# A change to a kernel

A Trainium2 kernel in Tile for eight cores. Each change is traced through the code before it is run; then its result is given, and at the end why.

## The inputs

From the reference program:

~~~python
kernel_name = 'mk_cond_seq_d2_seqx_r2_972a48'
~~~

The reference program's inputs, by name, type and shape, before any split over the cores:

~~~text
x: bfloat16 [8, 512, 512]
cond_256: bfloat16 [8, 128]
L0_cond_attn_gamma_w: bfloat16 [512, 128]
L0_cond_attn_beta_w: bfloat16 [512, 128]
L0_cond_W_q: bfloat16 [512, 512]
L0_cond_W_k: bfloat16 [512, 512]
L0_cond_W_v: bfloat16 [512, 512]
L0_cond_W_o: bfloat16 [512, 512]
L0_cond_attn_alpha_w: bfloat16 [512, 128]
L0_cond_ffn_gamma_w: bfloat16 [512, 128]
L0_cond_ffn_beta_w: bfloat16 [512, 128]
L0_cond_gate_w: bfloat16 [2048, 512]
L0_cond_hidden_w: bfloat16 [2048, 512]
L0_cond_out_w: bfloat16 [512, 2048]
L0_cond_out_b: bfloat16 [512]
L0_cond_ffn_alpha_w: bfloat16 [512, 128]
L1_cond_norm_w: bfloat16 [512, 128]
L1_cond_up_w: bfloat16 [4096, 512]
L1_cond_down_w: bfloat16 [512, 2048]
~~~

## The kernel

This version passes the check below. Lines that stand in the diff are not repeated here, as marked.

~~~python
from concourse import mybir
import concourse.bass as bass
from concourse.masks import make_identity
AF = mybir.ActivationFunctionType
ALU = mybir.AluOpType
AX = mybir.AxisListType
ET = mybir.EngineType
BF = mybir.dt.bfloat16
F16 = mybir.dt.float16
F32 = mybir.dt.float32
def input_shard_spec():
    return {
        "x": (("core_a", "core_b", "hbm"), None, None),
        "cond_256": (("core_a", "core_b", "hbm"), None),
    }
def kernel(tc, ins, outs):
    nc = tc.nc
    P = 128
    SC = float((16 / 512) ** 0.5)
    x = ins["x"]
    cond = ins["cond_256"]
    out = outs[0]
    from contextlib import ExitStack
    with ExitStack() as es:
# ... lines 25 to 44 stand in the diff
        load_mod("L0_cond_attn_beta_w")
        def wtile(key, rows):
            return wp.tile([P, 4, rows], BF, name="w_" + key)
        wA = wp.tile([P, 4, 4, 512], BF, tag="wA", name="wA")
        WqT, WkT, WvT, WoT = (wA[:, i] for i in range(4))
        gT = wtile("gate", 2048)
        hT_w = wtile("hid", 2048)
        upT = wtile("up", 4096)
        outT = wp.tile([P, 16, 512], BF, name="w_out")
        dnT = wp.tile([P, 16, 512], BF, name="w_dn")
# ... lines 55 to 62 stand in the diff
            return f
        def thunk_cols(dst, key, c0, n):
# ... lines 65 to 99 stand in the diff
                nc.vector.tensor_scalar(out=cv[:, 16:20], in0=pc[:, 0:4], scalar1=1.0, scalar2=None, op0=ALU.add)
            else:
# ... lines 102 to 302 stand in the diff
            for t in range(4):
                cc.remote_dma_broadcast_einops(every[t], mine[:, t, :], remote_sem=sems[t], repeat="R p f -> S p R f")
            for t in range(4):
                cc.wait_inc(sems[t], 16, acquire=[every[t]])
        for t in range(4):
            nc.sync.dma_start(out=out[:, t * 128:(t + 1) * 128, :].rearrange("r p d -> p r d"), in_=every[t])
~~~

## The check

Each version is built for the chip and then run in the instruction-level simulator with its race detector on. The run must end, and the outputs must be finite and agree with the reference within bounds. A version can fail by a data race, a semaphore race, a deadlock, NaN or inf, wrong values, a read of memory that it has not written, or a refusal by the build. The simulator fills memory that was never written with NaN and refuses most reads of bytes that still belong to an earlier tile. Tile gives a tile its slot at its first write; tiles of one tag take their slots in the order in which the code first writes them, while other ready work may be reordered; a deadlock over slots is found when the kernel is built.

## Change 1, to the kernel above

~~~diff
--- before.py
+++ after.py
@@ -25,20 +25,20 @@
         wp = es.enter_context(tc.sbuf_pool(name="wp", bufs=1))
         sp = es.enter_context(tc.sbuf_pool(name="sp", bufs=1))
         rp = es.enter_context(tc.sbuf_pool(name="rp", bufs=2))
-        pp = es.enter_context(tc.sbuf_pool(name="pp", bufs=3))
-        ps_s = es.enter_context(tc.psum_pool(name="ps_s", bufs=3))
+        pp = es.enter_context(tc.sbuf_pool(name="pp", bufs=4))
+        ps_s = es.enter_context(tc.psum_pool(name="ps_s", bufs=2))
         ps_o = es.enter_context(tc.psum_pool(name="ps_o", bufs=1))
         ps_t = es.enter_context(tc.psum_pool(name="ps_t", bufs=1))
-        ps_m = es.enter_context(tc.psum_pool(name="ps_m", bufs=3))
-        es.enter_context(tc.manual_schedule(engines={ET.SP}))
+        ps_m = es.enter_context(tc.psum_pool(name="ps_m", bufs=2))
+        es.enter_context(tc.manual_schedule())
         xs = sp.tile([P, 4, 512], BF, name="xs")
         tT = sp.tile([P, 1], BF, name="tT")
-        nc.scalar.dma_start(out=xs[:], in_=x[0].rearrange("(t p) d -> p t d", p=P))
         nc.scalar.dma_start(out=tT[:], in_=cond.rearrange("b c -> c b"))
+        nc.sync.dma_start(out=xs[:], in_=x[0].rearrange("(t p) d -> p t d", p=P))
         outb = sp.tile([P, 512], BF, name="outb")
         modw = {}
         def load_mod(key):
-            t = sp.tile([P, 512], BF, tag="modw", bufs=4, name="mw_" + key)
+            t = sp.tile([P, 512], BF, name="mw_" + key)
             nc.sync.dma_start_transpose(out=t[:].rearrange("p (a r) -> p a r", a=1), in_=ins[key][:, :])
             modw[key] = t
         load_mod("L0_cond_attn_gamma_w")
@@ -55,8 +55,6 @@
         nc.sync.dma_start_transpose(out=WqT, in_=ins["L0_cond_W_q"][:, :])
         nc.sync.dma_start_transpose(out=WkT, in_=ins["L0_cond_W_k"][:, :])
         nc.sync.dma_start_transpose(out=WvT, in_=ins["L0_cond_W_v"][:, :])
-        nc.sync.dma_start_transpose(out=WoT, in_=ins["L0_cond_W_o"][:, :])
-        load_mod("L0_cond_attn_alpha_w")
         def thunk_rows(dst, key, r0, n):
             def f():
                 nc.sync.dma_start_transpose(out=dst[:, :, r0:r0 + n], in_=ins[key][r0:r0 + n, :])
@@ -65,35 +63,44 @@
             def f():
                 nc.sync.dma_start_transpose(out=dst[:, c0:c0 + n, :], in_=ins[key][:, c0 * 128:(c0 + n) * 128])
             return f
-        queue = []
-        queue.append(lambda: [load_mod(k) for k in ("L0_cond_ffn_gamma_w", "L0_cond_ffn_beta_w", "L0_cond_ffn_alpha_w", "L1_cond_norm_w")])
+        def mods(*keys):
+            return lambda: [load_mod(k) for k in keys]
+        load = {}
+        def when(n, *fs):
+            load.setdefault(n, []).extend(fs)
+        G = lambda r, n: thunk_rows(gT, "L0_cond_gate_w", r, n)
+        H = lambda r, n: thunk_rows(hT_w, "L0_cond_hidden_w", r, n)
+        U = lambda r, n: thunk_rows(upT, "L1_cond_up_w", r, n)
+        when(-1, mods("L0_cond_attn_alpha_w"), lambda: nc.sync.dma_start_transpose(out=WoT, in_=ins["L0_cond_W_o"][:, :]), G(0, 512))
+        when(3, mods("L0_cond_ffn_gamma_w", "L0_cond_ffn_beta_w"))
+        when(5, H(0, 512))
+        when(9, G(512, 512))
+        when(13, H(512, 512))
+        when(17, G(1024, 512))
+        when(19, H(1024, 512))
+        when(21, G(1536, 512))
+        when(23, H(1536, 512))
+        when(31, mods("L0_cond_ffn_alpha_w", "L1_cond_norm_w"), thunk_cols(outT, "L0_cond_out_w", 0, 8), thunk_cols(outT, "L0_cond_out_w", 8, 8))
+        when(32, thunk_cols(dnT, "L1_cond_down_w", 0, 8), thunk_cols(dnT, "L1_cond_down_w", 8, 8))
         for i in range(4):
-            queue.append(thunk_rows(gT, "L0_cond_gate_w", i * 512, 512))
-            queue.append(thunk_rows(hT_w, "L0_cond_hidden_w", i * 512, 512))
-        for i in range(4):
-            queue.append(thunk_cols(outT, "L0_cond_out_w", i * 4, 4))
-        for i in range(8):
-            queue.append(thunk_rows(upT, "L1_cond_up_w", (i // 2) * 512 + (i % 2) * 2048, 512))
-        for i in range(4):
-            queue.append(thunk_cols(dnT, "L1_cond_down_w", i * 4, 4))
-        def pop(n):
-            for _ in range(n):
-                if queue:
-                    queue.pop(0)()
+            when(33, U(2048 + i * 512, 512), U(i * 512, 512))
+        mhalf = sp.tile([P, 4], F32, name="mhalf")
+        nc.gpsimd.memset(mhalf[:], -0.5)
         ident = sp.tile([P, P], F16, name="ident")
         make_identity(nc, ident[:])
-        mhalf = sp.tile([P, 4], F32, name="mhalf")
-        nc.gpsimd.memset(mhalf[:], -0.5)
         ones_f = sp.tile([P, P], F32, name="ones_f")
         nc.gpsimd.memset(ones_f[:], 1.0)
         m1536 = sp.tile([P, 1], F32, name="m1536")
         nc.gpsimd.memset(m1536[:], -1536.0)
         trep = sp.tile([P, P], BF, name="trep")
-        nc.vector.tensor_scalar(out=trep[:], in0=ones_f[:], scalar1=tT[:, 0:1], scalar2=None, op0=ALU.mult)
         nc.gpsimd.dma_start(out=outb[:], in_=ins["L0_cond_out_b"].rearrange("(a d) -> a d", a=1).broadcast_to([P, 512]))
+        def mm_tile(name):
+            return ps_m.tile([P, 512], F32, tag="mm", name=name)
+        def pair_tile(name):
+            return ps_s.tile([P, 2, 512], F32, tag="s", name=name)
         cv = sp.tile([P, 20], F32, name="cv")
         def modvec(i, key):
-            pc = ps_m.tile([P, 512], F32, tag="mm", name="pc")
+            pc = mm_tile("pc")
             for c in range(4):
                 nc.tensor.matmul(pc[:, c:c + 1], lhsT=modw[key][:, c * 128:(c + 1) * 128], rhs=tT[:, 0:1], start=True, stop=True)
             if i == 4:
@@ -102,201 +109,370 @@
                 nc.vector.tensor_copy(cv[:, 4 * i:4 * i + 4], pc[:, 0:4])
         def alphavec(key, name):
             a = sp.tile([P, 512], F32, name=name)
-            pc = ps_m.tile([P, 512], F32, tag="mm", name="pca")
+            pc = mm_tile("pca")
             nc.tensor.matmul(pc[:], lhsT=trep[:], rhs=modw[key][:], start=True, stop=True)
-            nc.scalar.copy(a[:], pc[:])
+            nc.vector.tensor_copy(a[:], pc[:])
             return a
-        def rstd_of(src, name):
+        h1T = sp.tile([P, 4, 512], F16, tag="hT", name="h1T")
+        xn0 = sp.tile([P, 4, 512], F16, tag="V", name="xn0")
+        ss0 = sp.tile([P, 8], F32, name="ss0")
+        for t in range(4):
             junk = rp.tile([P, 512], BF, tag="junk", name="junk")
-            ss = rp.tile([P, 2], F32, tag="ss", bufs=4, name="ss")
-            nc.scalar.activation(out=junk[:], in_=src, func=AF.Square, accum_out=ss[:, 0:1])
-            nc.gpsimd.tensor_scalar(out=ss[:, 1:2], in0=ss[:, 0:1], scalar1=1.0 / 512, scalar2=1e-6, op0=ALU.mult, op1=ALU.add)
-            rs = rp.tile([P, 1], F32, tag="rs", bufs=4, name="rs")
-            nc.gpsimd.tensor_tensor(out=rs[:], in0=ss[:, 1:2], in1=mhalf[:, 0:1], op=ALU.pow)
-            return rs
-        def norm_T(src_of, tiles, dst, col0, gcol, bcol):
-            n = len(tiles)
-            for i, t in enumerate(tiles):
-                rs = rstd_of(src_of(t), "n")
-                xn = rp.tile([P, 512], F16, tag="xn", name="xn")
-                nc.vector.tensor_scalar(out=xn[:], in0=src_of(t), scalar1=rs[:, 0:1], scalar2=None, op0=ALU.mult)
-                pt = ps_t.tile([P, 4, 128], F16, tag="pt", name="pt")
-                for c in range(4):
-                    nc.tensor.transpose(out=pt[:, c, :], in_=xn[:, c * 128:(c + 1) * 128], identity=ident[:])
-                for c in range(4):
-                    o = dst[:, c, col0 + i * 128:col0 + (i + 1) * 128]
-                    if bcol is None:
-                        nc.scalar.activation(out=o, in_=pt[:, c, :], func=AF.Copy, scale=cv[:, gcol + c:gcol + c + 1])
-                    else:
-                        nc.scalar.activation(out=o, in_=pt[:, c, :], func=AF.Identity, scale=cv[:, gcol + c:gcol + c + 1], bias=cv[:, bcol + c:bcol + c + 1])
+            if t % 2 == 0:
+                nc.scalar.activation(out=junk[:], in_=xs[:, t, :], func=AF.Square, accum_out=ss0[:, t:t + 1])
+            else:
+                nc.vector.tensor_tensor_reduce(out=junk[:], in0=xs[:, t, :], in1=xs[:, t, :], scale=1.0, scalar=0.0, op0=ALU.mult, op1=ALU.add, accum_out=ss0[:, t:t + 1])
+        nc.gpsimd.tensor_scalar(out=ss0[:, 4:8], in0=ss0[:, 0:4], scalar1=1.0 / 512, scalar2=1e-6, op0=ALU.mult, op1=ALU.add)
+        rs0 = sp.tile([P, 4], F32, name="rs0")
+        nc.gpsimd.tensor_tensor(out=rs0[:], in0=ss0[:, 4:8], in1=mhalf[:], op=ALU.pow)
+        nc.vector.tensor_scalar(out=trep[:], in0=ones_f[:], scalar1=tT[:, 0:1], scalar2=None, op0=ALU.mult)
         modvec(0, "L0_cond_attn_gamma_w")
         modvec(1, "L0_cond_attn_beta_w")
-        h1T = sp.tile([P, 4, 512], F16, tag="hT", name="h1T")
-        norm_T(lambda t: xs[:, t, :], range(4), h1T, 0, 0, 4)
+        for t in range(4):
+            if t == 3:
+                nc.scalar.activation(out=xn0[:, t, :], in_=xs[:, t, :], func=AF.Copy, scale=rs0[:, t:t + 1])
+            else:
+                nc.vector.tensor_scalar(out=xn0[:, t, :], in0=xs[:, t, :], scalar1=rs0[:, t:t + 1], scalar2=None, op0=ALU.mult)
+        for c2 in range(2):
+            ptp = pair_tile("pt0")
+            for c in (2 * c2, 2 * c2 + 1):
+                pt = ptp[:, c % 2, :].bitcast(F16)
+                for t in range(4):
+                    nc.tensor.transpose(out=pt[:, t * 128:(t + 1) * 128], in_=xn0[:, t, c * 128:(c + 1) * 128], identity=ident[:])
+                src = pt[:, 0:512]
+                if c % 2 == 0:
+                    nc.scalar.activation(out=h1T[:, c, :], in_=src, func=AF.Identity, scale=cv[:, c:c + 1], bias=cv[:, 4 + c:5 + c])
+                else:
+                    nc.vector.tensor_scalar(out=h1T[:, c, :], in0=src, scalar1=cv[:, c:c + 1], scalar2=cv[:, 4 + c:5 + c], op0=ALU.mult, op1=ALU.add)
+        for f in load[-1]:
+            f()
+        tab = {}
+        def at(n, kind, fn):
+            tab.setdefault((n, kind), []).append(fn)
         QT = sp.tile([P, 4, 512], F16, name="QT")
         KT = sp.tile([P, 4, 512], F16, name="KT")
         V = sp.tile([P, 4, 512], F16, tag="V", name="V")
-        def proj_q(g):
-            p = ps_m.tile([P, 512], F32, tag="mm", name="pq")
-            for c in range(4):
-                nc.tensor.matmul(p[:], lhsT=WqT[:, c, g * 128:(g + 1) * 128], rhs=h1T[:, c, :], start=c == 0, stop=c == 3)
-            nc.scalar.activation(out=QT[:, g, :], in_=p[:], func=AF.Copy, scale=SC)
-        def proj_k(g):
-            p = ps_m.tile([P, 512], F32, tag="mm", name="pk")
-            for c in range(4):
-                nc.tensor.matmul(p[:], lhsT=WkT[:, c, g * 128:(g + 1) * 128], rhs=h1T[:, c, :], start=c == 0, stop=c == 3)
-            nc.scalar.copy(KT[:, g, :], p[:])
-        def proj_v(t):
-            p = ps_m.tile([P, 512], F32, tag="mm", name="pv")
-            for c in range(4):
-                nc.tensor.matmul(p[:], lhsT=h1T[:, c, t * 128:(t + 1) * 128], rhs=WvT[:, c, :], start=c == 0, stop=c == 3)
-            nc.vector.tensor_copy(V[:, t, :], p[:])
+        st = {}
+        def proj(n, kind, g, evac):
+            def pe():
+                p = st[kind, g] = mm_tile("p" + kind)
+                for c in range(4):
+                    if kind == "v":
+                        nc.tensor.matmul(p[:], lhsT=h1T[:, c, g * 128:(g + 1) * 128], rhs=WvT[:, c, :], start=c == 0, stop=c == 3)
+                    else:
+                        W = WqT if kind == "q" else WkT
+                        nc.tensor.matmul(p[:], lhsT=W[:, c, g * 128:(g + 1) * 128], rhs=h1T[:, c, :], start=c == 0, stop=c == 3)
+            def ev():
+                p = st.pop((kind, g))
+                if kind == "q":
+                    nc.scalar.activation(out=QT[:, g, :], in_=p[:], func=AF.Copy, scale=SC)
+                else:
+                    d = KT if kind == "k" else V
+                    (nc.scalar.copy if evac == "act" else nc.vector.tensor_copy)(d[:, g, :], p[:])
+            if n is None:
+                pe()
+                ev()
+            else:
+                at(n, "pe", pe)
+                at(n + 1, "act" if kind == "q" else evac, ev)
+        proj(None, "q", 0, "act")
+        proj(None, "k", 0, "dve")
+        proj(0, "q", 1, "act")
+        proj(0, "k", 1, "dve")
+        proj(1, "v", 0, "dve")
+        proj(2, "q", 2, "act")
+        proj(2, "k", 2, "dve")
+        proj(3, "v", 1, "dve")
+        proj(4, "q", 3, "act")
+        proj(4, "k", 3, "dve")
+        proj(5, "v", 2, "dve")
+        proj(6, "v", 3, "dve")
         x1 = sp.tile([P, 4, 512], F32, name="x1")
         x2 = x1
         h2T = sp.tile([P, 4, 512], F16, name="h2T")
-        woF = sp.tile([P, 4, 512], F16, name="woF")
-        def attn_group(qt, g, rsum):
-            nm = rp.tile([P, 4], F32, tag="nm", bufs=4, name="nm")
-            pr = pp.tile([P, 4, 512], F16, tag="pr", name="pr")
-            for j in range(4):
-                s = ps_s.tile([P, 512], F32, tag="s", name="s")
-                nc.tensor.matmul(s[:], lhsT=QT[32 * j:32 * j + 32, g, qt * 128:(qt + 1) * 128], rhs=KT[32 * j:32 * j + 32, g, :], start=True, stop=True)
-                nc.vector.tensor_reduce(out=nm[:, j:j + 1], in_=s[:], axis=AX.X, op=ALU.max, negate=True)
-                nc.scalar.activation(out=pr[:, j, :], in_=s[:], func=AF.Exp, bias=nm[:, j:j + 1], scale=1.0, accum_out=rsum[:, 4 * g + j:4 * g + j + 1])
-            pT = pp.tile([P, 16, 128], F16, tag="pT", name="pT")
-            nc.sync.dma_start_transpose(out=pT[:], in_=pr[:].rearrange("p a b -> p (a b)"))
-            return pT
-        def av_group(po, g, pT):
-            for j in range(4):
-                h = 4 * g + j
-                for kt in range(4):
-                    nc.tensor.matmul(po[:, h * 32:(h + 1) * 32], lhsT=pT[:, j * 4 + kt, :], rhs=V[:, kt, h * 32:(h + 1) * 32], start=kt == 0, stop=kt == 3)
-        def attn_finish(qt, po, rsum):
-            rec = rp.tile([P, 16], F32, tag="rec", name="rec")
-            nc.vector.reciprocal(rec[:], rsum[:])
-            o = rp.tile([P, 512], F16, tag="xn", name="osb")
-            nc.vector.tensor_tensor(out=o[:].rearrange("p (h d) -> p h d", h=16), in0=po[:].rearrange("p (h d) -> p h d", h=16),
-                                    in1=rec[:].rearrange("p (h a) -> p h a", a=1).broadcast_to([P, 16, 32]), op=ALU.mult)
-            pt = ps_t.tile([P, 4, 128], F16, tag="pt", name="pto")
-            for c in range(4):
-                nc.tensor.transpose(out=pt[:, c, :], in_=o[:, c * 128:(c + 1) * 128], identity=ident[:])
-            oT = rp.tile([P, 4, 128], F16, tag="oT", name="oT")
-            nc.scalar.copy(oT[:], pt[:])
-            py = ps_m.tile([P, 512], F32, tag="mm", name="py")
-            for c in range(4):
-                nc.tensor.matmul(py[:], lhsT=oT[:, c, :], rhs=woF[:, c, :], start=c == 0, stop=c == 3)
-            nc.vector.tensor_tensor(out=x1[:, qt, :], in0=py[:], in1=xs[:, qt, :], op=ALU.add)
-        for g in range(4):
-            proj_q(g)
-            proj_k(g)
-        for t in range(4):
-            proj_v(t)
-        pop(1)
-        for qt in range(4):
-            rsum = rp.tile([P, 16], F32, tag="rsum", name="rsum")
-            po = ps_o.tile([P, 512], F32, tag="po", name="po")
-            for g in range(4):
-                pT = attn_group(qt, g, rsum)
-                av_group(po, g, pT)
-                pop(1 if qt < 3 else 2)
-            if qt == 0:
-                a_bc = alphavec("L0_cond_attn_alpha_w", "a_bc")
+        h3T = sp.tile([P, 4, 512], F16, tag="hT", name="h3T")
+        bc = {}
+        fb = sp.tile([P, 512], F32, name="fb")
+        at(8, "pe", lambda: bc.update(a=alphavec("L0_cond_attn_alpha_w", "a_bc")))
+        def ffmods():
+            modvec(2, "L0_cond_ffn_gamma_w")
+            modvec(3, "L0_cond_ffn_beta_w")
+        at(13, "pe", ffmods)
+        def late_mods():
+            bc.update(f=alphavec("L0_cond_ffn_alpha_w", "f_bc"))
+            modvec(4, "L1_cond_norm_w")
+            nc.gpsimd.tensor_tensor(out=fb[:], in0=outb[:], in1=bc["f"][:], op=ALU.mult)
+            nc.gpsimd.tensor_scalar(out=bc["f"][:], in0=bc["f"][:], scalar1=0.5, scalar2=None, op0=ALU.mult)
+        at(45, "pe", late_mods)
+        def add_fb(t):
+            return lambda: nc.gpsimd.tensor_tensor(out=x1[:, t, :], in0=x1[:, t, :], in1=fb[:], op=ALU.add)
+        for t in range(4):
+            at(46 + t, "dve", add_fb(t))
+        rsums = {}
+        pos = {}
+        pTs = {}
+        prs = {}
+        def s_pair(n):
+            i, half = n // 2, n % 2
+            qt, g = i // 4, i % 4
+            if half == 0:
+                prs[i] = pp.tile([P, 4, 512], F16, tag="pr", bufs=3, name="pr")
+            if i % 4 == 0 and half == 0:
+                rsums[qt] = rp.tile([P, 16], F32, tag="rsum", name="rsum")
+            s = pair_tile("s")
+            nm = rp.tile([P, 2], F32, tag="nm", bufs=4, name="nm")
+            for jj in range(2):
+                j = 2 * half + jj
+                nc.tensor.matmul(s[:, jj, :], lhsT=QT[32 * j:32 * j + 32, g, qt * 128:(qt + 1) * 128], rhs=KT[32 * j:32 * j + 32, g, :], start=True, stop=True)
+            nc.vector.tensor_reduce(out=nm[:], in_=s[:], axis=AX.X, op=ALU.max, negate=True)
+            return s, nm
+        def exp_pair(n, s, nm):
+            i, half = n // 2, n % 2
+            qt, g = i // 4, i % 4
+            for jj in range(2):
+                j = 2 * half + jj
+                nc.scalar.activation(out=prs[i][:, j, :], in_=s[:, jj, :], func=AF.Exp, bias=nm[:, jj:jj + 1], scale=1.0, accum_out=rsums[qt][:, 4 * g + j:4 * g + j + 1])
+            if half == 1:
+                pTs[i] = pp.tile([P, 16, 128], F16, tag="pT", bufs=4, name="pT")
+                nc.sync.dma_start_transpose(out=pTs[i][:], in_=prs.pop(i)[:].rearrange("p a b -> p (a b)"))
+        def av_group(i):
+            def f():
+                qt, g = i // 4, i % 4
+                if g == 0:
+                    pos[qt] = ps_o.tile([P, 512], F32, tag="po", name="po")
+                po, pT = pos[qt], pTs.pop(i)
+                for j in range(4):
+                    h = 4 * g + j
+                    for kt in range(4):
+                        nc.tensor.matmul(po[:, h * 32:(h + 1) * 32], lhsT=pT[:, j * 4 + kt, :], rhs=V[:, kt, h * 32:(h + 1) * 32], start=kt == 0, stop=kt == 3)
+            return f
+        for i in range(16):
+            at({0: 7, 1: 7, 2: 8}.get(i, 2 * i + 4), "pe", av_group(i))
+        def norm_chain(n, t, dst, gcol, bcol):
+            d = {}
+            def sq():
+                junk = rp.tile([P, 512], BF, tag="junk", name="junk")
+                ss = rp.tile([P, 2], F32, tag="ss", bufs=4, name="ss")
+                nc.scalar.activation(out=junk[:], in_=x1[:, t, :], func=AF.Square, accum_out=ss[:, 0:1])
+                nc.gpsimd.tensor_scalar(out=ss[:, 1:2], in0=ss[:, 0:1], scalar1=1.0 / 512, scalar2=1e-6, op0=ALU.mult, op1=ALU.add)
+                rs = d["rs"] = rp.tile([P, 1], F32, tag="rs", bufs=4, name="rs")
+                nc.gpsimd.tensor_tensor(out=rs[:], in0=ss[:, 1:2], in1=mhalf[:, 0:1], op=ALU.pow)
+            def xn():
+                x = d["xn"] = rp.tile([P, 512], F16, tag="xn", name="xn")
+                nc.vector.tensor_scalar(out=x[:], in0=x1[:, t, :], scalar1=d["rs"][:, 0:1], scalar2=None, op0=ALU.mult)
+            def tr():
+                pt = d["pt"] = ps_t.tile([P, 8, 128], F16, tag="pt", name="pt")
                 for c in range(4):
-                    nc.gpsimd.tensor_tensor(out=woF[:, c, :], in0=WoT[:, c, :], in1=a_bc[:], op=ALU.mult)
-                f_bc = alphavec("L0_cond_ffn_alpha_w", "f_bc")
-                modvec(2, "L0_cond_ffn_gamma_w")
-                modvec(3, "L0_cond_ffn_beta_w")
-                modvec(4, "L1_cond_norm_w")
-            attn_finish(qt, po, rsum)
-            norm_T(lambda t: x1[:, t, :], [qt], h2T, qt * 128, 8, 12)
-        pop(100)
-        fb = sp.tile([P, 512], F32, name="fb")
-        nc.gpsimd.tensor_tensor(out=fb[:], in0=outb[:], in1=f_bc[:], op=ALU.mult)
-        for c in range(16):
-            nc.gpsimd.tensor_tensor(out=outT[:, c, :].bitcast(F16), in0=outT[:, c, :], in1=f_bc[:], op=ALU.mult)
-        gtall = wp.tile([P, 2, 16, 256], BF, tag="wA", name="gtall")
-        def ffn(half):
-            t0 = half * 256
-            gt = gtall[:, half]
-            for fc in range(8):
-                pg = ps_m.tile([P, 2, 256], F32, tag="mm", name="pg")
-                ph = ps_m.tile([P, 2, 256], F32, tag="mm", name="ph")
-                for k in range(2):
-                    f = (fc * 2 + k) * 128
-                    for c in range(4):
-                        nc.tensor.matmul(pg[:, k, :], lhsT=gT[:, c, f:f + 128], rhs=h2T[:, c, t0:t0 + 256], start=c == 0, stop=c == 3)
-                sil = rp.tile([P, 2, 256], F32, tag="sil", name="sil")
-                nc.scalar.activation(out=sil[:], in_=pg[:], func=AF.Silu)
-                for k in range(2):
-                    f = (fc * 2 + k) * 128
-                    for c in range(4):
-                        nc.tensor.matmul(ph[:, k, :], lhsT=hT_w[:, c, f:f + 128], rhs=h2T[:, c, t0:t0 + 256], start=c == 0, stop=c == 3)
-                nc.vector.tensor_tensor(out=gt[:, fc * 2:fc * 2 + 2, :], in0=ph[:], in1=sil[:], op=ALU.mult)
-            for i in range(2):
-                t = half * 2 + i
-                xb = rp.tile([P, 512], F32, tag="xb", name="xb")
-                nc.gpsimd.tensor_tensor(out=xb[:], in0=x1[:, t, :], in1=fb[:], op=ALU.add)
-                py = ps_m.tile([P, 512], F32, tag="mm", name="pf")
+                    nc.tensor.transpose(out=pt[:, c, :], in_=d["xn"][:, c * 128:(c + 1) * 128], identity=ident[:])
+            def raw():
+                raw = rp.tile([P, 4, 128], F16, tag="raw", name="raw")
+                nc.scalar.copy(raw[:], d["pt"][:, 0:4, :])
+                for c in range(4):
+                    o = dst[:, c, t * 128:(t + 1) * 128]
+                    if bcol is None:
+                        nc.gpsimd.tensor_scalar(out=o, in0=raw[:, c, :], scalar1=cv[:, gcol + c:gcol + c + 1], scalar2=None, op0=ALU.mult)
+                    else:
+                        nc.gpsimd.tensor_scalar(out=o, in0=raw[:, c, :], scalar1=cv[:, gcol + c:gcol + c + 1], scalar2=cv[:, bcol + c:bcol + c + 1], op0=ALU.mult, op1=ALU.add)
+            at(n, "act", sq)
+            at(n + 1, "dve", xn)
+            at(n + 2, "pe", tr)
+            at(n + 3, "act", raw)
+        def attn_finish(qt, n):
+            d = {}
+            def nrm():
+                rec = rp.tile([P, 16], F32, tag="rec", name="rec")
+                nc.vector.reciprocal(rec[:], rsums[qt][:])
+                o = d["o"] = rp.tile([P, 512], F16, tag="xn", name="osb")
+                nc.vector.tensor_tensor(out=o[:].rearrange("p (h d) -> p h d", h=16), in0=pos[qt][:].rearrange("p (h d) -> p h d", h=16),
+                                        in1=rec[:].rearrange("p (h a) -> p h a", a=1).broadcast_to([P, 16, 32]), op=ALU.mult)
+            def tr():
+                pt = d["pt"] = ps_t.tile([P, 8, 128], F16, tag="pt", name="pto")
+                for c in range(4):
+                    nc.tensor.transpose(out=pt[:, c, :], in_=d["o"][:, c * 128:(c + 1) * 128], identity=ident[:])
+            def cp():
+                oT = d["oT"] = rp.tile([P, 4, 128], F16, tag="oT", name="oT")
+                nc.scalar.copy(oT[:], d["pt"][:, 0:4, :])
+            def op():
+                py = d["py"] = ps_t.tile([P, 512], F32, tag="pt", name="py")
+                for c in range(4):
+                    nc.tensor.matmul(py[:], lhsT=d["oT"][:, c, :], rhs=WoT[:, c, :], start=c == 0, stop=c == 3)
+            def res():
+                tmp = rp.tile([P, 512], F32, tag="tmp", name="tmp")
+                nc.vector.tensor_tensor(out=tmp[:], in0=d["py"][:], in1=bc["a"][:], op=ALU.mult)
+                nc.gpsimd.tensor_tensor(out=x1[:, qt, :], in0=tmp[:], in1=xs[:, qt, :], op=ALU.add)
+            at(n + 1, "dve", nrm)
+            at(n + 2, "pe", tr)
+            at(n + 3, "act", cp)
+            at(n + 3, "pe", op)
+            at(n + 4, "dve", res)
+            norm_chain(n + 5, qt, h2T, 8, 12)
+        gtall = wp.tile([P, 4, 16, 128], BF, name="gtall", tag="wA")
+        def ffn_chunk(t, fc, n, n2):
+            t0 = t * 128
+            d = {}
+            def mm(key, W):
+                def f():
+                    p = d[key] = mm_tile(key).rearrange("p (a b) -> p a b", a=4) if False else ps_m.tile([P, 4, 128], F32, tag="mm", name=key)
+                    for k in range(4):
+                        r = (fc * 4 + k) * 128
+                        for c in range(4):
+                            nc.tensor.matmul(p[:, k, :], lhsT=W[:, c, r:r + 128], rhs=h2T[:, c, t0:t0 + 128], start=c == 0, stop=c == 3)
+                return f
+            def tanh():
+                th = d["th"] = rp.tile([P, 4, 128], F32, tag="sil", name="th")
+                nc.scalar.activation(out=th[:], in_=d["pg"][:], func=AF.Tanh, scale=0.5)
+            def u():
+                nc.vector.scalar_tensor_tensor(out=d["th"][:], in0=d["th"][:], scalar=1.0, in1=d["pg"][:], op0=ALU.add, op1=ALU.mult)
+            def g():
+                nc.vector.tensor_tensor(out=gtall[:, t, 4 * fc:4 * fc + 4, :], in0=d["ph"][:], in1=d["th"][:], op=ALU.mult)
+            at(n, "pe", mm("pg", gT))
+            at(n + 1, "act", tanh)
+            at(n + 1, "dve2", u)
+            at(n2, "pe", mm("ph", hT_w))
+            at(n2 + 1, "dve", g)
+        def ffn_out(t, n):
+            d = {}
+            def mm(f0):
+                def f():
+                    if f0 == 0:
+                        d["py"] = mm_tile("pyo")
+                    for f in range(f0, f0 + 8):
+                        nc.tensor.matmul(d["py"][:], lhsT=gtall[:, t, f, :], rhs=outT[:, f, :], start=f == 0, stop=f == 15)
+                return f
+            def res():
+                tmp = rp.tile([P, 512], F32, tag="tmp", name="tmpo")
+                nc.vector.tensor_tensor(out=tmp[:], in0=d["py"][:], in1=bc["f"][:], op=ALU.mult)
+                nc.gpsimd.tensor_tensor(out=x2[:, t, :], in0=tmp[:], in1=x1[:, t, :], op=ALU.add)
+            at(n, "pe", mm(0))
+            at(n + 1, "pe", mm(8))
+            at(n + 2, "dve", res)
+            norm_chain(n + 3, t, h3T, 16, None)
+        for t in range(4):
+            attn_finish(t, 8 * t + 10)
+            for fc in range(4):
+                ffn_chunk(t, fc, 8 * t + 19 + 2 * fc, 8 * t + 20 + 2 * fc)
+        OUT0 = 51
+        for t in range(4):
+            ffn_out(t, OUT0 + 2 * t)
+        ab = sp.tile([P, 8], F32, name="ab")
+        asum = sp.tile([P, 1], F32, name="asum")
+        wm = sp.tile([P, 1], F32, name="wm")
+        ws = sp.tile([P, 1], F32, name="ws")
+        def wq_abs(i):
+            def f():
+                jb = rp.tile([P, 1024], BF, tag="jb", bufs=1, name="jb")
+                nc.scalar.activation(out=jb[:], in_=dnT[:, 2 * i:2 * i + 2, :].rearrange("p a b -> p (a b)"), func=AF.Abs, accum_out=ab[:, i:i + 1])
+            return f
+        def wq_scale():
+            nc.vector.tensor_reduce(out=asum[:], in_=ab[:], axis=AX.X, op=ALU.add)
+            pws = mm_tile("pws")
+            nc.tensor.matmul(pws[:, 0:1], lhsT=ones_f[:], rhs=asum[:], start=True, stop=True)
+            nc.vector.tensor_scalar(out=wm[:], in0=pws[:, 0:1], scalar1=1.0 / (512 * 2048), scalar2=1e-5, op0=ALU.mult, op1=ALU.max)
+            nc.vector.reciprocal(ws[:], wm[:])
+        def wq_round(i):
+            def f():
+                wa = rp.tile([P, 1024], F16, tag="wa", bufs=1, name="wa")
+                src = dnT[:, 2 * i:2 * i + 2, :].rearrange("p a b -> p (a b)")
+                nc.vector.tensor_scalar(out=wa[:], in0=src, scalar1=ws[:, 0:1], scalar2=1536.0, op0=ALU.mult, op1=ALU.add)
+                nc.vector.tensor_scalar(out=wa[:], in0=wa[:], scalar1=1535.0, scalar2=1537.0, op0=ALU.max, op1=ALU.min)
+                nc.vector.tensor_scalar(out=src, in0=wa[:], scalar1=-1536.0, scalar2=None, op0=ALU.add)
+            return f
+        for i in range(8):
+            at(44 + i, "act", wq_abs(i))
+            at(54 + i, "dve2", wq_round(i))
+        at(53, "dve2", wq_scale)
+        mine = sp.tile([P, 4, 512], BF, tag="V", name="mine")
+        L1S = OUT0 + 8
+        def l1(t):
+            b = L1S + 4 * t
+            d = {}
+            def up(s):
+                def f():
+                    if s == 0:
+                        d["hb"] = pp.tile([P, 2048], BF, tag="pr", bufs=3, name="hb")
+                        d["am"] = rp.tile([P, 4], F32, tag="am", name="am")
+                        d["am4"] = rp.tile([P, 4], F32, tag="am4", name="am4")
+                    p = d["p", s] = pair_tile("pgl")
+                    for half, off in ((0, 2048), (1, 0)):
+                        for c in range(4):
+                            nc.tensor.matmul(p[:, half, :], lhsT=h3T[:, c, t * 128:(t + 1) * 128], rhs=upT[:, c, off + s * 512:off + (s + 1) * 512], start=c == 0, stop=c == 3)
+                return f
+            def gelu(s):
+                def f():
+                    ge = d["ge"] = rp.tile([P, 512], F32, tag="sil", name="ge")
+                    nc.scalar.activation(out=ge[:], in_=d["p", s][:, 0, :], func=AF.Gelu)
+                return f
+            def mul(s):
+                def f():
+                    hb, am4 = d["hb"], d["am4"]
+                    nc.vector.tensor_tensor(out=hb[:, s * 512:(s + 1) * 512], in0=d["p", s][:, 1, :], in1=d["ge"][:], op=ALU.mult)
+                    nc.vector.tensor_reduce(out=am4[:, s:s + 1], in_=hb[:, s * 512:(s + 1) * 512], axis=AX.X, op=ALU.max, apply_absolute_value=True)
+                return f
+            def quant():
+                am, am4, hb = d["am"], d["am4"], d["hb"]
+                nc.vector.tensor_reduce(out=am[:, 0:1], in_=am4[:], axis=AX.X, op=ALU.max)
+                nc.vector.tensor_scalar(out=am[:, 1:2], in0=am[:, 0:1], scalar1=1e-5, scalar2=1.0 / 127, op0=ALU.max, op1=ALU.mult)
+                nc.vector.reciprocal(am[:, 2:3], am[:, 1:2])
+                nc.vector.tensor_tensor(out=am[:, 3:4], in0=am[:, 1:2], in1=wm[:], op=ALU.mult)
+                hq = d["hq"] = hb[:].bitcast(F16)
+                nc.vector.tensor_scalar(out=hq, in0=hb[:], scalar1=am[:, 2:3], scalar2=1536.0, op0=ALU.mult, op1=ALU.add)
+                d["hqT"] = pp.tile([P, 16, 128], BF, tag="pT", bufs=4, name="hqT")
+            def tq(q):
+                def f():
+                    pt = d["pt", q] = (ps_t if q == 0 else ps_o).tile([P, 8, 128], F16, tag="pt" if q == 0 else "po", name="ptq")
+                    for k in range(8):
+                        nc.tensor.transpose(out=pt[:, k, :], in_=d["hq"][:, (8 * q + k) * 128:(8 * q + k + 1) * 128], identity=ident[:])
+                return f
+            def ev(q, eng):
+                def f():
+                    o, i = d["hqT"][:, 8 * q:8 * q + 8, :], d["pt", q][:]
+                    if eng == "act":
+                        nc.scalar.activation(out=o, in_=i, func=AF.Identity, bias=m1536[:, 0:1], scale=1.0)
+                    else:
+                        nc.vector.tensor_scalar(out=o, in0=i, scalar1=-1536.0, scalar2=None, op0=ALU.add)
+                return f
+            def down():
+                py = d["py"] = mm_tile("pd")
                 for f in range(16):
-                    nc.tensor.matmul(py[:], lhsT=gt[:, f, i * 128:(i + 1) * 128], rhs=outT[:, f, :].bitcast(F16), start=f == 0, stop=f == 15)
-                nc.vector.tensor_tensor(out=x2[:, t, :], in0=py[:], in1=xb[:], op=ALU.add)
-        ffn(0)
-        ffn(1)
-        ab = sp.tile([P, 8], F32, name="ab")
-        for i in range(8):
-            jb = rp.tile([P, 1024], BF, tag="jb", bufs=1, name="jb")
-            nc.scalar.activation(out=jb[:], in_=dnT[:, 2 * i:2 * i + 2, :].rearrange("p a b -> p (a b)"), func=AF.Abs, accum_out=ab[:, i:i + 1])
-        asum = sp.tile([P, 1], F32, name="asum")
-        nc.vector.tensor_reduce(out=asum[:], in_=ab[:], axis=AX.X, op=ALU.add)
-        pws = ps_m.tile([P, 512], F32, tag="mm", name="pws")
-        nc.tensor.matmul(pws[:, 0:1], lhsT=ones_f[:], rhs=asum[:], start=True, stop=True)
-        wm = sp.tile([P, 1], F32, name="wm")
-        nc.vector.tensor_scalar(out=wm[:], in0=pws[:, 0:1], scalar1=1.0 / (512 * 2048), scalar2=1e-5, op0=ALU.mult, op1=ALU.max)
-        ws = sp.tile([P, 1], F32, name="ws")
-        nc.vector.reciprocal(ws[:], wm[:])
-        for i in range(8):
-            wa = rp.tile([P, 1024], F16, tag="wa", bufs=1, name="wa")
-            src = dnT[:, 2 * i:2 * i + 2, :].rearrange("p a b -> p (a b)")
-            dst = src
-            nc.gpsimd.tensor_scalar(out=wa[:], in0=src, scalar1=ws[:, 0:1], scalar2=1536.0, op0=ALU.mult, op1=ALU.add)
-            nc.gpsimd.tensor_scalar(out=wa[:], in0=wa[:], scalar1=1535.0, scalar2=1537.0, op0=ALU.max, op1=ALU.min)
-            nc.gpsimd.tensor_scalar(out=dst, in0=wa[:], scalar1=-1536.0, scalar2=None, op0=ALU.add)
-        h3T = sp.tile([P, 4, 512], F16, tag="hT", name="h3T")
-        mine = sp.tile([P, 4, 512], BF, tag="V", name="mine")
-        def l1(t):
-            norm_T(lambda tt: x2[:, tt, :], [t], h3T, t * 128, 16, None)
-            hb = pp.tile([P, 2048], BF, tag="pr", name="hb")
-            am = rp.tile([P, 4], F32, tag="am", name="am")
-            am4 = rp.tile([P, 4], F32, tag="am4", name="am4")
+                    nc.tensor.matmul(py[:], lhsT=d["hqT"][:, f, :], rhs=dnT[:, f, :], start=f == 0, stop=f == 15)
+            def fin():
+                nc.vector.scalar_tensor_tensor(out=mine[:, t, :], in0=d["py"][:], scalar=d["am"][:, 3:4], in1=x2[:, t, :], op0=ALU.mult, op1=ALU.add)
             for s in range(4):
-                pg = ps_m.tile([P, 512], F32, tag="mm", name="pgl")
-                for c in range(4):
-                    nc.tensor.matmul(pg[:], lhsT=h3T[:, c, t * 128:(t + 1) * 128], rhs=upT[:, c, 2048 + s * 512:2048 + (s + 1) * 512], start=c == 0, stop=c == 3)
-                ge = rp.tile([P, 512], F32, tag="sil", name="ge")
-                nc.scalar.activation(out=ge[:], in_=pg[:], func=AF.Gelu)
-                pv = ps_m.tile([P, 512], F32, tag="mm", name="pvl")
-                for c in range(4):
-                    nc.tensor.matmul(pv[:], lhsT=h3T[:, c, t * 128:(t + 1) * 128], rhs=upT[:, c, s * 512:(s + 1) * 512], start=c == 0, stop=c == 3)
-                nc.vector.tensor_tensor(out=hb[:, s * 512:(s + 1) * 512], in0=pv[:], in1=ge[:], op=ALU.mult)
-                nc.vector.tensor_reduce(out=am4[:, s:s + 1], in_=hb[:, s * 512:(s + 1) * 512], axis=AX.X, op=ALU.max, apply_absolute_value=True)
-            nc.vector.tensor_reduce(out=am[:, 0:1], in_=am4[:], axis=AX.X, op=ALU.max)
-            nc.vector.tensor_scalar(out=am[:, 1:2], in0=am[:, 0:1], scalar1=1e-5, scalar2=1.0 / 127, op0=ALU.max, op1=ALU.mult)
-            nc.vector.reciprocal(am[:, 2:3], am[:, 1:2])
-            nc.vector.tensor_tensor(out=am[:, 3:4], in0=am[:, 1:2], in1=wm[:], op=ALU.mult)
-            hq = hb[:].bitcast(F16)
-            nc.vector.tensor_scalar(out=hq, in0=hb[:], scalar1=am[:, 2:3], scalar2=1536.0, op0=ALU.mult, op1=ALU.add)
-            hqT = pp.tile([P, 16, 128], BF, tag="pT", name="hqT")
-            for q in range(4):
-                pt = ps_t.tile([P, 4, 128], F16, tag="pt", name="ptq")
-                for k in range(4):
-                    nc.tensor.transpose(out=pt[:, k, :], in_=hq[:, (4 * q + k) * 128:(4 * q + k + 1) * 128], identity=ident[:])
-                nc.scalar.activation(out=hqT[:, 4 * q:4 * q + 4, :], in_=pt[:], func=AF.Identity, bias=m1536[:, 0:1], scale=1.0)
-            py = ps_m.tile([P, 512], F32, tag="mm", name="pd")
-            for f in range(16):
-                nc.tensor.matmul(py[:], lhsT=hqT[:, f, :], rhs=dnT[:, f, :], start=f == 0, stop=f == 15)
-            nc.vector.scalar_tensor_tensor(out=mine[:, t, :], in0=py[:], scalar=am[:, 3:4], in1=x2[:, t, :], op0=ALU.mult, op1=ALU.add)
+                at(b + s, "pe", up(s))
+                at(b + s + 1, "act", gelu(s))
+                at(b + s + 1, "dve2", mul(s))
+            at(b + 4, "dve2", quant)
+            if t < 3:
+                at(b + 5, "pe", tq(0))
+                at(b + 6, "act", ev(0, "act"))
+                at(b + 6, "pe", tq(1))
+                at(b + 7, "act", ev(1, "act"))
+                at(b + 7, "pe", down)
+                at(b + 8, "dve", fin)
+            else:
+                at(b + 5, "pe", tq(0))
+                at(b + 5, "pe", tq(1))
+                at(b + 6, "act", ev(0, "act"))
+                at(b + 6, "dve", ev(1, "dve"))
+                at(b + 6, "pe", down)
+                at(b + 7, "dve", fin)
         for t in range(4):
             l1(t)
+        def run(n, kind):
+            for f in tab.pop((n, kind), ()):
+                f()
+        for n in range(L1S + 24):
+            if n < 32:
+                s, nm = s_pair(n)
+            run(n, "dve")
+            run(n, "act")
+            run(n, "dve2")
+            if n < 32:
+                exp_pair(n, s, nm)
+            for f in load.pop(n, ()):
+                f()
+            run(n, "pe")
+        assert len(tab) == 0, list(tab)
         every = [(gT if t < 2 else hT_w)[:, 2 * (t % 2):2 * (t % 2) + 2, :].rearrange("p a (b d) -> p (a b) d", d=512) for t in range(4)]
         with tc.collective(replica_groups=[list(range(8))], shared_outs=every, sems=4) as cc:
             sems = cc.sems
~~~

### Trace

1. The hunks, in order.
   - Pools: `pp` goes to 4, `ps_s` and `ps_m` to 2. `manual_schedule()` now covers every engine.
   - `xs` loads from the sync queue. `load_mod` tiles lose the shared tag, so each has its own slot.
   - `WoT` and the later weights move to `when(n, ...)` steps.
   - `mm_tile` and `pair_tile` are new; `s` tiles are `[P, 2, 512]` F32.
   - The first norm is written out with `xn0` (tag `V`) and `tensor_tensor_reduce`.
   - Projections, attention, norms, FFN and L1 become entries `at(n, kind, fn)`, run by one loop over `n`.
   - `woF` disappears; the output projection reads `WoT`, and alpha is applied in `res`.
   - `gtall` is `[P, 4, 16, 128]`, tag `wA`, in `wp` (bufs=1).
   - The FFN uses Tanh, and the rounding of `dnT` moves to VectorE.

2. PSUM. `ps_s` holds 2 × 4096 bytes, which is 4 banks. `ps_o` takes 1, `ps_t` 1 and `ps_m` 2. The total is 8, the bank count the Trainium skill's PSUM page gives. `pt0` is a bitcast of one 2 KiB half to 1024 F16, of which 512 are written. It fits.

3. Does `ps_m` (2 slots) block? Before the loop, q0 and k0 are each evacuated at once. At n=0, q1 and k1 fill both slots, and they are evacuated at n=1 before v0 in the `pe` part. For FFN t=0, `pg` is written at 19 and last read by `u` at 20; `ph` is written at 20 and read by `g` at 21; the next `pg` is at 21 `pe`, after `dve`. Within one trip the order `dve`, `act`, `dve2`, `pe` frees slots first.

4. Does `ps_t` (1 slot) block? For qt=0 (n=10): `tr` at 12, `cp` at 13 `act`, `op` writes `py` at 13 `pe`, `res` reads at 14, then `norm_chain(15)` transposes at 17 and `raw` reads at 18. The qt=1 `tr` is at 20. Each reader is emitted before the next writer.

5. Are the moved weight loads written before their readers? `load[-1]` writes `WoT` and gate rows 0 to 511 before the loop. `H(0)` at 5 and `G(512)` at 9 precede the FFN at 19 and later. `outT` at 31 precedes 51, `dnT` at 32 precedes `wq_abs(0)` at 44, and `upT` at 33 precedes 59. `ffmods` at 13 follows its loads at 3, and `late_mods` at 45 follows 31. `fb` is written at 45 and read at 46. All names have a writer first.

6. Tags `V` and `hT`. `xn0` is read by the `pt0` transposes, all emitted before `V` gets its first write at n=2. `V` is last read by `av_group(15)` at 34, and `mine` is first written at 59+8=67. `h1T` is last read by projection v3 at 6, and `h3T` is first written at 51+3+3=57. Both orders go forward.

7. Attention slots. `pr` i is filled at 2i and 2i+1 and read by the transpose issued at 2i+1, with 3 slots. `pT` has 4 slots: groups 0 and 1 are consumed at 7, 2 at 8, 3 at 10, and i at 2i+4. The fifth `pT`, i=4, is written at 9, after group 0's read at 7. No backward edge.

8. Tag `wA`, one slot. `wA` contains `WqT, WkT, WvT, WoT`. Does every reader of it come before the first write of `gtall`? The removed code copied `WoT` into `woF` by `nc.gpsimd.tensor_tensor(out=woF[:, c, :], in0=WoT[:, c, :], ...)` in the qt=0 trip, well before `ffn(0)`. Now the line is `nc.tensor.matmul(py[:], lhsT=d["oT"][:, c, :], rhs=WoT[:, c, :], ...)`, placed by `at(n + 3, "pe", op)` with n = 8·qt+10. The reads fall at 13, 21, 29 and 37.
   - The first write of `gtall` is `nc.vector.tensor_tensor(out=gtall[:, t, 4 * fc:4 * fc + 4, :], ...)` for t=0, fc=0: n2 = 20, so `dve` at 21.
   - At 21 `dve` precedes `pe`, so three readers of `wA`, at 21, 29 and 37, are emitted after a write that needs its slot.

9. Can anything resolve that? The release of `wA` depends on all its accessors, the matmul at 37 included. That matmul needs `oT`, copied at 37 from the transposes at 36, which read `osb`, written by VectorE in `nrm` at n = 34+1 = 35. With `manual_schedule()` on all engines, the VectorE instruction at 35 stays behind the one at 21. The one at 21 needs the slot, the slot needs PE at 37, and PE at 37 needs VectorE at 35. This is a closed cycle. Even the reader at 21 sits behind it: its `res` at 22 and the later `tensor_reduce` calls are on VectorE. No semaphore value breaks it.

10. Space, in bytes per partition. `wp`: 114688. `sp`: about 48512. `pp`: 3·4096 + 4·4096 = 28672. `rp`: 20480 of large tiles plus about 768 of small ones padded to 32 bytes. The total is about 213120, against 224 − 16 KiB = 212992, a figure the Trainium skill's SBUF page calls approximate. Without padding of the small tiles the sum lies below the limit. This is too close to settle, and stays a second possibility, as a build refusal.

11. Operand legality. GpSimd work reads `raw`, `tmp`, `xs`, `x1` and `fb`, all in SBUF, as PSUM is closed to it. `u` reads one PSUM tensor, `pg`, beside SBUF `th`; `g` reads one, `ph`. VectorE transposes of layout are absent. No fault here.

12. Weighing. The cycle over the `wA` slot is met on every schedule that keeps program order, and it is found when the kernel is built. The space sum is a rival only by a margin of about a hundred bytes. The forecast is a deadlock over the single `wA` slot, with `gtall` waiting for `WoT` readers that stand behind it.

Verdict before the run: it deadlocks (chance of passing: 6 in 100).

### Result

The version was refused by the build.

~~~text
ValueError: Not enough space for pool "pp" with 28 kb per partition, max_allocated=0 in MemoryType.SB. There was 27.71875 kb per partition left
Pool allocated at kernel.py:34
~~~

## Trying a fix

Step 10 found it: `pp` needs 28 KiB, 27.71875 remain, 288 bytes short. The untagged `load_mod` tiles cost 3072 bytes more than four slots; their early readers allow sharing. The patch also opens the `wA` cycle of steps 8 and 9, using one slot per matrix at no space.

~~~diff
--- before.py
+++ after.py
@@ -39,5 +39,5 @@
         modw = {}
         def load_mod(key):
-            t = sp.tile([P, 512], BF, name="mw_" + key)
+            t = sp.tile([P, 512], BF, tag="modw", bufs=4, name="mw_" + key)
             nc.sync.dma_start_transpose(out=t[:].rearrange("p (a r) -> p a r", a=1), in_=ins[key][:, :])
             modw[key] = t
@@ -46,6 +46,6 @@
         def wtile(key, rows):
             return wp.tile([P, 4, rows], BF, name="w_" + key)
-        wA = wp.tile([P, 4, 4, 512], BF, tag="wA", name="wA")
-        WqT, WkT, WvT, WoT = (wA[:, i] for i in range(4))
+        wA = [wp.tile([P, 4, 512], BF, tag="wA%d" % i, name="wA%d" % i) for i in range(4)]
+        WqT, WkT, WvT, WoT = (w[:] for w in wA)
         gT = wtile("gate", 2048)
         hT_w = wtile("hid", 2048)
@@ -307,5 +307,5 @@
             at(n + 4, "dve", res)
             norm_chain(n + 5, qt, h2T, 8, 12)
-        gtall = wp.tile([P, 4, 16, 128], BF, name="gtall", tag="wA")
+        gtall = [wp.tile([P, 16, 128], BF, tag="wA%d" % t, name="gtall%d" % t) for t in range(4)]
         def ffn_chunk(t, fc, n, n2):
             t0 = t * 128
@@ -325,5 +325,5 @@
                 nc.vector.scalar_tensor_tensor(out=d["th"][:], in0=d["th"][:], scalar=1.0, in1=d["pg"][:], op0=ALU.add, op1=ALU.mult)
             def g():
-                nc.vector.tensor_tensor(out=gtall[:, t, 4 * fc:4 * fc + 4, :], in0=d["ph"][:], in1=d["th"][:], op=ALU.mult)
+                nc.vector.tensor_tensor(out=gtall[t][:, 4 * fc:4 * fc + 4, :], in0=d["ph"][:], in1=d["th"][:], op=ALU.mult)
             at(n, "pe", mm("pg", gT))
             at(n + 1, "act", tanh)
@@ -338,5 +338,5 @@
                         d["py"] = mm_tile("pyo")
                     for f in range(f0, f0 + 8):
-                        nc.tensor.matmul(d["py"][:], lhsT=gtall[:, t, f, :], rhs=outT[:, f, :], start=f == 0, stop=f == 15)
+                        nc.tensor.matmul(d["py"][:], lhsT=gtall[t][:, f, :], rhs=outT[:, f, :], start=f == 0, stop=f == 15)
                 return f
             def res():
~~~

Four `modw` slots free 3072 bytes against the missing 288. Their reuse runs forward: attention gamma and beta are read before the loop, attention alpha at 8. `WqT`, `WkT` and `WvT` are last read by 6, before their `gtall` slices start at 21, 29 and 37. `WoT` is last read at 37, before 45. The remaining risk is a fault that the build refusal hid, in the rewritten arithmetic or the fixed order of all engines. Chance of passing: 77 in 100.

The patched version passed the check.

The run passed, so the space now suffices and the build finds no cycle over slots. It does not test the four `gtall` slots alone, since the deadlock itself was never reported, and the patched version was not run on a chip. The patch cures the shortage. It gives up the separate slot for each `load_mod` tile: the later loads wait for the readers of earlier ones. Sharing `jb` and `wa` would free another 2048 bytes.

## Why change 1 failed

The rule is a sum: a pool takes `bufs` slots for each of its tags, and all SBUF pools that are open at the same time must together fit the 208 KiB or so per partition that the Trainium skill's SBUF page gives as usable. Before the change, `tag="modw", bufs=4` and three `pT` slots kept the sum below it. The change also added 4096 bytes with the fourth `pT` slot and 2048 with `raw`; dropping `woF` returned 4096.

The slot cycle has its own rule: a tile that shares a slot waits for every reader of the whole earlier tile. `woF` had kept those reads early. With one slot per matrix, each `gtall` piece waits only for the readers of its own matrix.

On a chip. The build refuses this version, so no program exists and nothing reaches a chip.

The trace in hindsight. Step 10 reached the fault and then set it aside. Its total, 213120 bytes, already exceeds 212992 by 128, yet it reads "too close to settle", and step 12 calls space "a rival only by a margin of about a hundred bytes". It let unpadded small tiles count as an open case, although it had itself padded them to 32 bytes. With the padding applied, the printed shapes forecast a refusal. The message puts the shortage at 288 bytes, 160 more than this sum against the approximate limit gives, so a sum that ends just below 212992 would not have been safe either. Step 12 also ranked the slot cycle first without asking which fault the build meets first: the message shows that space for the pools ran out.

The second fault, the `gtall` wait on `WoT` readers in steps 8 and 9, follows from the printed order, but no run reported it. The patched version does not have it: `WoT` shares its slot only with the last `gtall` piece, first written at 45, after the last read at 37. One clause of step 9 is wrong: the `WoT` matmul at 21 does not sit behind the `gtall` write, since its `osb` is written by VectorE at 19 and only its `res` at 22 waits. The readers at 29 and 37 do depend on later VectorE work, so the cycle stands.

To carry over. When a change drops a shared tag or adds slots, sum every SBUF pool that is open at the same time, with small tiles padded; if the padded sum exceeds the limit, even by a hundred bytes, forecast a build refusal ahead of a slot deadlock.
